# A change to a kernel

A Trainium2 kernel in raw Bass. Each change is traced through the code before it is run; then its result is given, and at the end why.

## The inputs

From the reference program:

~~~python
kernel_name = 'mk_macaron_d1_jaxref_r8_12f43a'
~~~

The reference program's inputs, by name, type and shape:

~~~text
L0_attn_x: float32 [8, 1024, 128]
L0_attn_w_q: float32 [128, 128]
L0_attn_w_k: float32 [128, 128]
L0_attn_w_v: float32 [128, 128]
L0_ffn_input_ids: int32 [2, 64]
L0_ffn_gate_w: float32 [16, 128]
L0_ffn_gate_b: float32 [16]
L0_ffn_w13: float32 [16, 128, 128]
L0_ffn_w2: float32 [16, 128, 64]
L0_ffn_w13_s: float32 [128, 128]
L0_ffn_w2_s: float32 [128, 64]
~~~

## The kernel

This version passes the check below. Parts that the changes do not touch are left out, as marked.

~~~python
from contextlib import ExitStack
import numpy as np
import concourse.bass as bass
from concourse import mybir
P = 128
B, M, D = 8, 1024, 128
INTER, NEXP, TOPK = 64, 16, 4
ROUTE_SCALE = 2.5
EPS = 1e-5
TILE = 512
NB = TILE // P
TILES = B * M // TILE
PAIRS = NEXP * INTER // P
UNITS = PAIRS + 1
QB = M // P
SCORE_SCALE = float(1.0 / np.sqrt(np.float32(D)))
MASKED = -3.0e38
SENTINEL, TAKEN = -3.0e38, 3.0e38
TINY = 1.0e-30
ROUTE = 15
PT_CHUNKS = 12
F32 = mybir.dt.float32
F32R = mybir.dt.float32r
ALU = mybir.AluOpType
ACT = mybir.ActivationFunctionType
AX_X = mybir.AxisListType.X
G_BANK, U_BANK, YT_BANK, CT_BANK, Y_BANK, T_BANK = (0, 1), (2, 3), 4, 5, 6, 7
PT_BANK, O_BANK, M_BANK = 4, 6, (5, 7)
STEP_ITEMS = [[("xnT", 0), ("xnT", 1)], [("qkv", 0), ("qkv", 1), ("qkv", 2)], [("qkv", 3), ("qkT", 0), ("qkv", 4)],
              [("qkv", 5), ("qkT", 1)], [("qkv", 6), ("qkv", 7)], [("qkT", 2)], [("qkT", 3)], []]
ITEMS = [item for step in STEP_ITEMS for item in step]
ROPE_BUFS = 4
EARLY = 2
COMB_LOADS = 2
def macaron(nc, x, w13T, w2T, wqkvT, gwT, gate_b, ident_d, mask_d, cos_d, sin_d, comb_d, out):
    x_v = x.rearrange("b (n p) d -> p (b n) d", p=P)
    out_v = out.rearrange("b (n p) d -> p (b n) d", p=P)
    with ExitStack() as ctx:
        def sb(name, shape, dt=F32):
            return ctx.enter_context(nc.sbuf_tensor(name, shape, dt))
        def sem(name):
            return ctx.enter_context(nc.semaphore(name))
        bank = ctx.enter_context(nc.psum_tensor("bank", [P, 8, 512], F32))
        X = sb("X", [P, (B + 1) * QB, D])
        ident = sb("ident", [P, P])
        w13_h = sb("w13_h", [P, UNITS * 2 - 1, P], F32R)
        w13_l = sb("w13_l", [P, UNITS * 2 - 1, P], F32R)
        w2_h = sb("w2_h", [P, UNITS, D], F32R)
        w2_l = sb("w2_l", [P, UNITS, D], F32R)
        wqkv_h = sb("wqkv_h", [P, 3 * D], F32R)
        wqkv_l = sb("wqkv_l", [P, 3 * D], F32R)
        gw_f = sb("gw_f", [P, NEXP])
        gw_hl = sb("gw_hl", [P, 2 * NEXP], F32R)
        gb = sb("gb", [P, NEXP])
        mask = sb("mask", [P, P], F32R)
        ident_r = sb("ident_r", [P, P], F32R)
        cos = sb("cos", [P, QB, 2, D])
        sin = sb("sin", [P, QB, 2, D])
        neg_half = sb("neg_half", [P, QB])
        stats = sb("stats", [P, QB, 6])
        mv = sb("mv", [P, QB, 2])
        var_eps = sb("var_eps", [P, QB])
        rstd = sb("rstd", [P, QB])
        xn = sb("xn", [P, QB, D])
        xh = [sb(f"xh{q}", [P, TILE], F32R) for q in range(2)]
        xl = [sb(f"xl{q}", [P, TILE], F32R) for q in range(2)]
        logit0 = sb("logit0", [P, NB, NEXP])
        near0 = sb("near0", [P, NB, NEXP])
        logit = sb("logit", [P, NB, NEXP])
        gsilu = sb("gsilu", [P, NB, NEXP])
        rlogit = sb("rlogit", [P, NB, NEXP])
        score = sb("score", [P, NB, NEXP])
        biased = sb("biased", [P, NB, NEXP + TOPK])
        top8 = sb("top8", [P, NB, 8])
        take = sb("take", [P, NB, 8])
        marked = sb("marked", [P, NB, NEXP + TOPK])
        chosen = sb("chosen", [P, NB, NEXP])
        wsel = sb("wsel", [P, NB, NEXP])
        wsum = sb("wsum", [P, NB])
        rsum = sb("rsum", [P, NB])
        comb = sb("comb", [P, NB, NEXP])
        combT = [sb(f"combT{q}", [NEXP, TILE]) for q in range(2)]
        h_h = [sb(f"h_h{k}", [P, TILE], F32R) for k in range(3)]
        h_l = [sb(f"h_l{k}", [P, TILE], F32R) for k in range(3)]
        qkv_both = sb("qkv_both", [P, 2, QB, 3 * D])
        qkv = [qkv_both[:, p, :, :] for p in range(2)]
        rope_c = [sb(f"rope_c{p}", [P, 2, D]) for p in range(ROPE_BUFS)]
        rope_s = [sb(f"rope_s{p}", [P, 2, D]) for p in range(ROPE_BUFS)]
        rot = [sb(f"rot{p}", [P, 2, D]) for p in range(ROPE_BUFS)]
        qkT = [sb(f"qkT{p}", [P, 2, 2, M], F32R) for p in range(2)]
        qkT_h = [qkT[p][:, 0, :, :] for p in range(2)]
        qkT_l = [qkT[p][:, 1, :, :] for p in range(2)]
        negmax = [sb(f"negmax{p}", [P, 1]) for p in range(2)]
        rowsum = [sb(f"rowsum{p}", [P, QB]) for p in range(2)]
        rrow = [sb(f"rrow{p}", [P, QB]) for p in range(2)]
        prob = [sb(f"prob{p}", [P, M]) for p in range(2)]
        probT = [sb(f"probT{p}", [P, QB, P]) for p in range(2)]
        comb_b = [qkT[q][:].bitcast(F32).rearrange("p a w m -> p (a w m)").rearrange("p (j t) -> p j t", t=TILE)
                  for q in range(2)]
        silu = [prob[q][:, 0:TILE] for q in range(2)]
        weighted = [prob[q][:, TILE:2 * TILE] for q in range(2)]
        h = [probT[q][:, 0:NB, :].rearrange("p a c -> p (a c)") for q in range(2)]
        yT = probT[0][:, NB:2 * NB, :].rearrange("p a c -> p (a c)")
        staged = qkv_both[:].rearrange("p a n d -> p (a n d)").rearrange("p (n c) -> p n c", c=P)
        parts, at = {}, 0
# ... lines 106 to 135 left out
        route_step = sem("route_step")
        combT_ready = sem("combT_ready")
        combT_done = sem("combT_done")
        gate_ready = sem("gate_ready")
        comb_written = sem("comb_written")
# ... lines 141 to 147 left out
        down_done = sem("down_done")
        yT_done = sem("yT_done")
        y_ready = sem("y_ready")
        x_done = sem("x_done")
# ... lines 152 to 176 left out
        early = slice(0, 2 * EARLY), slice(2 * EARLY, 2 * UNITS - 1)
        def wait(eng, s, n):
            if not isinstance(n, int) or n > 0:
                eng.wait_ge(s, n)
        def tile_blocks(T):
            return bass.ds(NB * T, NB)
        def ln_count(T):
            return T + 1 + ln_count.phase
        def ffn_phase(base):
            ln_count.phase = base // TILES
        block = ctx.enter_context(nc.Block())
        @block.sync
        def _(sp):
            def load(dst, src, s):
                sp.dma_start(dst, src).then_inc(s, 16)
            load(X[:, 0:NB, :], x_v[:, 0:NB, :], x_loaded[0])
            load(ident[:], ident_d, gate_loaded)
            load(gw_f[:], gwT, gate_loaded)
            load(gb[:], gate_b, gate_loaded)
# ... lines 196 to 200 left out
            def comb_rows(T, q):
                sp.wait_ge(combT_done, T + 1)
                sp.dma_start(comb_d[q], combT[q][:]).then_inc(comb_written, 16)
                sp.wait_ge(comb_written, 16 * (T + 1))
                src = comb_d[q].rearrange("(j a) t -> a j t", a=2)
                n = PAIRS // COMB_LOADS
                for g in range(COMB_LOADS):
                    for a in range(2):
                        sp.dma_start(comb_b[q][a * INTER:(a + 1) * INTER, n * g:n * (g + 1), :],
                                     src[a:a + 1, n * g:n * (g + 1), :].to_broadcast([INTER, n, TILE])
                                     ).then_inc(comb_loaded[g], 16)
            def store(t):
                sp.wait_ge(x_done, TILES + 1 + t)
                sp.dma_start(out_v[:, tile_blocks(t), :], X[:, tile_blocks(t), :]).then_inc(stored, 16)
            def ffn(base, stores):
                comb_rows(base, 0)
                if stores:
                    sp.wait_ge(scores_ready, B * QB)
                else:
                    load(wqkv_f, wqkvT, attn_loaded)
                    load(mask_f, mask_d, attn_loaded)
                    load(cos[:], cos_d, attn_loaded)
                    load(sin[:], sin_d, attn_loaded)
                comb_rows(base + 1, 1)
                with sp.Fori(0, TILES // 2 - 1) as k:
                    for q in range(2):
                        comb_rows(base + 2 * k + 2 + q, q)
                        if stores:
                            store(2 * k + q)
                if stores:
                    store(TILES - 2)
                    store(TILES - 1)
# ... lines 233 to 237 left out
        def _(pool):
# ... lines 239 to 243 left out
            def low_half(lo, f, hi, done):
                nc.gpsimd.tensor_tensor(lo, f, hi.bitcast(F32), ALU.subtract).then_inc(done, 1)
            def ffn_rstd(T):
                pool.wait_ge(var_done, ln_count(T))
                nc.gpsimd.tensor_tensor(rstd[:, 0:NB], var_eps[:, 0:NB], neg_half[:, 0:NB],
                                        ALU.pow).then_inc(rstd_done, 1)
            def ffn_tile(T, q, last):
                for j in range(UNITS):
                    g, k = (q + j) % 2, j % 3
                    if j == 0:
                        wait(pool, h_lo_done, UNITS * T)
                    elif j == PAIRS:
                        pool.wait_ge(h_lo_done, UNITS * T + j)
                    pool.wait_ge(h_hi_done, UNITS * T + j + 1)
                    if j < PAIRS:
                        low_half(h_l[k][:], h[g], h_h[k][:], h_lo_done)
                    else:
                        low_half(h_h[k][INTER:P, :], h[g][0:INTER, :], h_h[k][0:INTER, :], h_lo_done)
                    if j == 5 and not last:
                        ffn_rstd(T + 2)
            def ffn(base):
                ffn_phase(base)
                ffn_rstd(base)
                ffn_rstd(base + 1)
                if base == 0:
                    pool.wait_ge(w13_hi[1], 1)
                    low_half(w13_l[:, early[1], :], w13_f[:, early[1], :], w13_h[:, early[1], :], w13_split[1])
                    pool.wait_ge(w2_hi, 1)
                    low_half(w2_l[:], w2_f, w2_h[:], w2_split)
                ffn_tile(base, 0, False)
                if base == 0:
                    pool.wait_ge(h_lo_done, UNITS)
                    pool.wait_ge(wqkv_hi, 1)
                    low_half(wqkv_l[:], wqkv_f, wqkv_h[:], wqkv_split)
                with pool.Fori(0, TILES // 2 - 1) as k:
                    ffn_tile(base + 2 * k + 1, 1, False)
                    ffn_tile(base + 2 * k + 2, 0, False)
                ffn_tile(base + TILES - 1, 1, True)
                pool.wait_ge(h_lo_done, UNITS * (base + TILES))
            def attn_rstd(b):
                pool.wait_ge(a_var_done, b + 1)
                nc.gpsimd.tensor_tensor(rstd[:], var_eps[:], neg_half[:], ALU.pow).then_inc(a_rstd_done, 1)
            def rope(b, p, n):
                s = n % ROPE_BUFS
                pool.wait_ge(qkv_done, QB * b + n + 1)
                src = qkv[p][:, n, 0:2 * D].rearrange("p (w i e) -> p w i e", w=2, e=2)[:, :, :, ::-1]
                nc.gpsimd.tensor_tensor(rope_s[s][:].rearrange("p w (i e) -> p w i e", e=2), src,
                                        sin[:, n, :, :].rearrange("p w (i e) -> p w i e", e=2),
                                        ALU.mult).then_inc(rope_s_done, 1)
                pool.wait_ge(rope_s_done, QB * b + n + 1)
                pool.wait_ge(rope_c_done, QB * b + n + 1)
                wait(pool, qkT_ready, QB // 2 * b + (n - ROPE_BUFS) // 2 + 1)
                nc.gpsimd.tensor_tensor(rot[s][:], rope_c[s][:], rope_s[s][:], ALU.add).then_inc(rot_done, 1)
            def attn_prep(b, p):
                for n in range(QB):
                    rope(b, p, n)
                attn_rstd(b + 1)
            ffn(0)
            pool.wait_ge(attn_loaded, 16 * 4)
            attn_rstd(0)
            attn_prep(0, 0)
            with pool.Fori(0, B // 2 - 1) as k:
                attn_prep(2 * k + 1, 1)
                attn_prep(2 * k + 2, 0)
            attn_prep(B - 1, 1)
            ffn(TILES)
        @block.scalar
        def _(act):
            def copy(dst, src):
                return nc.scalar.activation(dst, src, ACT.Copy)
            def ffn_xh(T, q):
                act.wait_ge(xnT_ready, T + 1)
                copy(xh[q][:], bank[:, T_BANK, :]).then_inc(xh_done, 1)
            def ffn_gsilu(T):
                act.wait_ge(route_step, ROUTE * T + 4)
                nc.scalar.activation(gsilu[:], logit[:], ACT.Silu).then_inc(gsilu_done, 1)
            def ffn_combT(T, q):
                act.wait_ge(combT_ready, T + 1)
                wait(act, comb_written, 16 * (T - 1))
                copy(combT[q][:], bank[0:NEXP, CT_BANK, :]).then_inc(combT_done, 1)
            def ffn_silu(T, q, j):
                g = (q + j) % 2
                rows = P if j < PAIRS else INTER
                act.wait_ge(gate_ready, UNITS * T + j + 1)
                if j >= 2:
                    act.wait_ge(weighted_done, PAIRS * T + j - 1)
                elif j == 1:
                    wait(act, h_done, UNITS * T)
                else:
                    wait(act, weighted_done, PAIRS * T)
                nc.scalar.activation(silu[g][0:rows, :], bank[0:rows, G_BANK[g], :], ACT.Silu).then_inc(silu_done, 1)
            def ffn_h_hi(T, q, j):
                rows = P if j < PAIRS else INTER
                act.wait_ge(h_done, UNITS * T + j + 1)
                wait(act, down_done, UNITS * T + j - 2)
                copy(h_h[j % 3][0:rows, :], h[(q + j) % 2][0:rows, :]).then_inc(h_hi_done, 1)
            def ffn_yT(T):
                act.wait_ge(down_done, UNITS * (T + 1))
                wait(act, y_ready, T)
                copy(yT, bank[:, Y_BANK, :]).then_inc(yT_done, 1)
            def ffn_tile(T, q, first, last, start):
                if not last:
                    ffn_xh(T + 1, 1 - q)
                for j in range(UNITS):
                    if j == 6 and not last:
                        ffn_combT(T + 1, 1 - q)
                    ffn_silu(T, q, j)
                    if j >= 1:
                        ffn_h_hi(T, q, j - 1)
                    elif not first:
                        ffn_h_hi(T - 1, 1 - q, UNITS - 1)
                    if j == 2:
                        if not first:
                            ffn_yT(T - 1)
                        if not last:
                            ffn_gsilu(T + 1)
            def ffn(base):
                start = base == 0
                if start:
                    act.wait_ge(gate_loaded, 16 * 3)
                    copy(gw_hl[:, 0:NEXP], gw_f[:]).then_inc(gw_hi, 1)
                    act.wait_ge(w13_loaded[0], 16)
                    copy(w13_h[:, early[0], :], w13_f[:, early[0], :]).then_inc(w13_hi[0], 1)
                ffn_xh(base, 0)
                if start:
                    act.wait_ge(w13_loaded[1], 16)
                    copy(w13_h[:, early[1], :], w13_f[:, early[1], :]).then_inc(w13_hi[1], 1)
                ffn_gsilu(base)
                if start:
                    act.wait_ge(w2_loaded, 16)
                    copy(w2_h[:], w2_f).then_inc(w2_hi, 1)
                ffn_combT(base, 0)
                ffn_tile(base, 0, True, False, start)
                if start:
                    act.wait_ge(attn_loaded, 16 * 4)
                    copy(wqkv_h[:], wqkv_f).then_inc(wqkv_hi, 1)
                    copy(mask[:], mask_f).then_inc(consts_rounded, 1)
                    copy(ident_r[:], ident[:]).then_inc(consts_rounded, 1)
                with act.Fori(0, TILES // 2 - 1) as k:
                    ffn_tile(base + 2 * k + 1, 1, False, False, False)
                    ffn_tile(base + 2 * k + 2, 0, False, False, False)
                T = base + TILES - 1
                ffn_tile(T, 1, False, True, False)
                ffn_h_hi(T, 1, UNITS - 1)
                ffn_yT(T)
            def attn_item(item, b, p):
                kind, n = item
                m = M_BANK[ITEMS.index(item) % 2]
                if kind == "xnT":
                    act.wait_ge(a_xnT_ready, 2 * b + n + 1)
                    copy(xh[n][:], bank[:, m, :]).then_inc(a_xh_done, 1)
                elif kind == "qkv":
                    act.wait_ge(qkv_ready, QB * b + n + 1)
                    copy(qkv[p][:, n, :], bank[:, m, 0:3 * D]).then_inc(qkv_done, 1)
                else:
                    act.wait_ge(qkT_ready, QB // 2 * b + n + 1)
                    copy(qkT_h[p][:, :, 2 * P * n:2 * P * (n + 1)],
                         bank[:, m, :].rearrange("p (w c) -> p w c", w=2)).then_inc(qkT_h_done, 1)
            def attn_exp(b, p, i):
                s, w = i % 2, (i + 1) * P
                act.wait_ge(negmax_done, QB * b + i + 1)
                if i >= 2:
                    act.wait_ge(probT_ready, PT_CHUNKS * b + chunk_index(i - 2, 1) + 1)
                else:
                    wait(act, probT_ready, PT_CHUNKS * (b - 1) + chunk_index(QB - 2 + i, 1) + 1)
                nc.scalar.activation(prob[s][:, 0:w],
                                     bank[:, 2 * s:2 * s + 2, :].rearrange("p a c -> p (a c)")[:, 0:w],
                                     ACT.Exp, bias=negmax[s][:],
                                     accum_out=rowsum[p][:, i:i + 1]).then_inc(exp_done, 1)
            def attn_probT(b, i, c):
                s, m = i % 2, chunk_index(i, c)
                blocks = min(4, i + 1 - 4 * c)
                act.wait_ge(probT_ready, PT_CHUNKS * b + m + 1)
                if c == 0 and i >= 2:
                    act.wait_ge(pv_ready, QB * b + i - 1)
                elif c == 0:
                    wait(act, pv_ready, QB * (b - 1) + QB - 1 + i)
                copy(probT[s][:, 4 * c:4 * c + blocks, :].rearrange("p a c -> p (a c)"),
                     bank[:, PT_BANK, 0:blocks * P]).then_inc(probT_done, 1)
            def attn_batch(b, p, last):
                for i in range(QB):
                    items = [] if last else STEP_ITEMS[i]
                    attn_probT(b, i, 0)
                    for item in items[:1]:
                        attn_item(item, b + 1, 1 - p)
                    if i >= 4:
                        attn_probT(b, i, 1)
                    if i + 1 < QB:
                        attn_exp(b, p, i + 1)
                    elif not last:
                        attn_exp(b + 1, 1 - p, 0)
                    for item in items[1:]:
                        attn_item(item, b + 1, 1 - p)
            ffn(0)
            for item in ITEMS:
                attn_item(item, 0, 0)
            attn_exp(0, 0, 0)
            attn_batch(0, 0, False)
            with act.Fori(0, B // 2 - 1) as k:
                attn_batch(2 * k + 1, 1, False)
                attn_batch(2 * k + 2, 0, False)
            attn_batch(B - 1, 1, True)
            ffn(TILES)
        @block.vector
        def _(dve):
            def low_half(lo, f, hi, done):
                nc.vector.tensor_tensor(lo, f, hi.bitcast(F32), ALU.subtract).then_inc(done, 1)
            def ln_stats(blocks, first_block, done, at=0):
                for n in range(blocks):
                    ins = nc.vector.bn_stats(stats[:, at + n, :], X[:, bass.ds(first_block + n, 1), :].rearrange("p a d -> p (a d)"))
                ins.then_inc(done, 1)
            def ln_mean_var(blocks, count, mv_sem, var_sem):
                for n in range(blocks):
                    ins = nc.vector.bn_aggr(mv[:, n, :], stats[:, n, :])
                ins.then_inc(mv_sem, 1)
                dve.wait_ge(mv_sem, count)
                nc.vector.tensor_scalar_add(var_eps[:, 0:blocks], mv[:, 0:blocks, 1], EPS).then_inc(var_sem, 1)
            def ln_apply(blocks, first_block, done, at=0):
                for n in range(at, at + blocks):
                    ins = nc.vector.tensor_scalar(xn[:, n, :], X[:, bass.ds(first_block + n - at, 1), :].rearrange("p a d -> p (a d)"),
                                                  mv[:, n, 0:1], rstd[:, n:n + 1], ALU.subtract, ALU.mult)
                ins.then_inc(done, 1)
            def ffn_xl(T, q):
                dve.wait_ge(xh_done, T + 1)
                nc.vector.tensor_tensor(xl[q][:], bank[:, T_BANK, :], xh[q][:].bitcast(F32),
                                        ALU.subtract).then_inc(xl_done, 1)
            def ffn_logit(T):
                r = ROUTE * T
                dve.wait_ge(logits_ready, T + 1)
                nc.vector.reduce_sum(logit0[:], bank[:, T_BANK, 0:NB * 2 * NEXP].rearrange("p (n a e) -> p n e a", n=NB, a=2),
                                     AX_X).then_inc(route_step, 1)
                dve.wait_ge(route_step, r + 1)
                nc.vector.tensor_scalar(near0[:], logit0[:], -TINY, TINY, ALU.max, ALU.min).then_inc(route_step, 1)
                dve.wait_ge(route_step, r + 2)
                nc.vector.tensor_tensor(near0[:], near0[:], logit0[:], ALU.is_equal).then_inc(route_step, 1)
                dve.wait_ge(route_step, r + 3)
                nc.vector.scalar_tensor_tensor(logit[:], near0[:], 2 * TINY, logit0[:], ALU.mult, ALU.add).then_inc(route_step, 1)
            def ffn_recip(T):
                dve.wait_ge(route_step, ROUTE * T + 4)
                nc.vector.reciprocal(rlogit[:], logit[:]).then_inc(route_step, 1)
            def ffn_score(T):
                r = ROUTE * T
                dve.wait_ge(gsilu_done, T + 1)
                dve.wait_ge(route_step, r + 5)
                nc.vector.tensor_tensor(score[:], gsilu[:], rlogit[:], ALU.mult).then_inc(route_step, 1)
                dve.wait_ge(route_step, r + 6)
                nc.vector.tensor_tensor(biased[:, :, 0:NEXP], score[:],
                                        gb[:].rearrange("p (a e) -> p a e", a=1).to_broadcast([P, NB, NEXP]),
                                        ALU.add).then_inc(route_step, 1)
            def ffn_biased(T):
                dve.wait_ge(route_step, ROUTE * T + 7)
            def ffn_max(T):
                for n in range(NB):
                    ins = nc.vector.max(top8[:, n, :], biased[:, n, 0:NEXP])
                ins.then_inc(route_step, 1)
            def ffn_top(T):
                dve.wait_ge(route_step, ROUTE * T + 8)
                nc.vector.tensor_copy(take[:, :, 0:TOPK], top8[:, :, 0:TOPK]).then_inc(route_step, 1)
            def ffn_take(T):
                dve.wait_ge(route_step, ROUTE * T + 9)
            def ffn_mark(T):
                for n in range(NB):
                    ins = nc.vector.match_replace(marked[:, n, :], take[:, n, :], biased[:, n, :], TAKEN)
                ins.then_inc(route_step, 1)
            def ffn_comb(T):
                r = ROUTE * T
                dve.wait_ge(route_step, r + 10)
                nc.vector.tensor_tensor(chosen[:], marked[:, :, 0:NEXP], biased[:, :, 0:NEXP],
# ... lines 512 to 518 left out
                dve.wait_ge(route_step, r + 14)
                wait(dve, combT_ready, T)
                nc.vector.scalar_tensor_tensor(comb[:], wsel[:], ROUTE_SCALE,
                                               rsum[:].rearrange("p (n e) -> p n e", e=1).to_broadcast([P, NB, NEXP]),
                                               ALU.mult, ALU.mult).then_inc(route_step, 1)
            def ffn_weighted(T, q, j):
                dve.wait_ge(silu_done, UNITS * T + j + 1)
                dve.wait_ge(comb_loaded[j * COMB_LOADS // PAIRS], 32 * (T + 1))
                nc.vector.tensor_tensor(weighted[j % 2], silu[(q + j) % 2], comb_b[q][:, j, :], ALU.mult).then_inc(weighted_done, 1)
            def ffn_h(T, q, j):
                g = (q + j) % 2
                wait(dve, h_lo_done, UNITS * T + j - 1)
                if j < PAIRS:
                    dve.wait_ge(weighted_done, PAIRS * T + j + 1)
                    dve.wait_ge(up_ready, PAIRS * T + j + 1)
                    nc.vector.tensor_tensor(h[g], weighted[j % 2], bank[:, U_BANK[j % 2], :], ALU.mult).then_inc(h_done, 1)
                else:
                    dve.wait_ge(silu_done, UNITS * T + j + 1)
                    nc.vector.tensor_tensor(h[g][0:INTER, :], silu[g][0:INTER, :], bank[INTER:P, G_BANK[g], :],
                                            ALU.mult).then_inc(h_done, 1)
            def ffn_stats(T, Tx):
                ln_stats(NB, NB * Tx, stats_done)
            def ffn_mean_var(T):
                ln_mean_var(NB, ln_count(T), mv_done, var_done)
            def ffn_xn(T, Tx):
                dve.wait_ge(rstd_done, ln_count(T))
                wait(dve, xnT_ready, T)
                ln_apply(NB, NB * Tx, xn_done)
            def residual(T, Tx):
                dve.wait_ge(y_ready, T + 1)
                xt = X[:, tile_blocks(Tx), :]
                nc.vector.scalar_tensor_tensor(xt, bank[:, YT_BANK, :].rearrange("p (n d) -> p n d", n=NB), 0.5, xt,
                                               ALU.mult, ALU.add).then_inc(x_done, 1)
            def ffn_tile(T, Tx, q, first, last):
                for j in range(UNITS):
                    if not last:
                        if j == 3:
                            ffn_biased(T + 1)
                        elif j == 4:
                            ffn_take(T + 1)
                        elif j == 6:
                            dve.wait_ge(stats_done, ln_count(T + 2))
                    if j < PAIRS:
                        ffn_weighted(T, q, j)
                    if not last:
                        if j == 2:
                            ffn_recip(T + 1)
                        elif j == 3:
                            ffn_max(T + 1)
                        elif j == 4:
                            ffn_mark(T + 1)
                    ffn_h(T, q, j)
                    if not last:
                        if j == 0:
                            ffn_xl(T + 1, 1 - q)
                        elif j == 1:
                            ffn_logit(T + 1)
                        elif j == 2:
                            ffn_score(T + 1)
                        elif j == 3:
                            ffn_top(T + 1)
                        elif j == 4:
                            ffn_comb(T + 1)
                        elif j == 5:
                            ffn_stats(T + 2, Tx + 2)
                        elif j == 6:
                            ffn_mean_var(T + 2)
                        elif j == 7:
                            ffn_xn(T + 2, Tx + 2)
                    if j == 6 and not first:
                        residual(T - 1, Tx - 1)
            def ffn(base):
                ffn_phase(base)
                start = base == 0
                if start:
                    dve.wait_ge(x_loaded[0], 16)
                ffn_stats(base, 0)
                dve.wait_ge(stats_done, ln_count(base))
                ffn_mean_var(base)
                if start:
                    dve.wait_ge(gw_hi, 1)
                    low_half(gw_hl[:, NEXP:2 * NEXP], gw_f[:], gw_hl[:, 0:NEXP], gw_split)
                ffn_xn(base, 0)
                if start:
                    dve.wait_ge(w13_hi[0], 1)
                    low_half(w13_l[:, early[0], :], w13_f[:, early[0], :], w13_h[:, early[0], :], w13_split[0])
                ffn_xl(base, 0)
                if start:
                    dve.wait_ge(x_loaded[1], 16)
                ffn_stats(base + 1, 1)
                ffn_logit(base)
                dve.wait_ge(stats_done, ln_count(base + 1))
                ffn_recip(base)
                ffn_mean_var(base + 1)
                if start:
                    dve.wait_ge(consts_set, 4)
                ffn_score(base)
                ffn_xn(base + 1, 1)
                ffn_biased(base)
                ffn_max(base)
                ffn_top(base)
                ffn_take(base)
                ffn_mark(base)
                ffn_comb(base)
                ffn_tile(base, 0, 0, True, False)
                if start:
                    dve.wait_ge(x_loaded[2], 16)
                with dve.Fori(0, TILES // 2 - 1) as k:
                    ffn_tile(base + 2 * k + 1, 2 * k + 1, 1, False, False)
                    ffn_tile(base + 2 * k + 2, 2 * k + 2, 0, False, False)
                ffn_tile(base + TILES - 1, TILES - 1, 1, False, True)
                residual(base + TILES - 1, TILES - 1)
            def attn_item(item, b, p):
                kind, n = item
                m = M_BANK[ITEMS.index(item) % 2]
                if kind == "xnT":
                    dve.wait_ge(a_xh_done, 2 * b + n + 1)
                    nc.vector.tensor_tensor(xl[n][:], bank[:, m, :], xh[n][:].bitcast(F32),
                                            ALU.subtract).then_inc(a_xl_done, 1)
                elif kind == "qkv":
                    s = n % ROPE_BUFS
                    dve.wait_ge(qkv_done, QB * b + n + 1)
                    wait(dve, rot_done, QB * b + n - ROPE_BUFS + 1)
                    nc.vector.tensor_tensor(rope_c[s][:], qkv[p][:, n, 0:2 * D].rearrange("p (w d) -> p w d", w=2),
                                            cos[:, n, :, :], ALU.mult).then_inc(rope_c_done, 1)
                else:
                    dve.wait_ge(qkT_h_done, QB // 2 * b + n + 1)
                    cols = slice(2 * P * n, 2 * P * (n + 1))
                    nc.vector.tensor_tensor(qkT_l[p][:, :, cols], bank[:, m, :].rearrange("p (w c) -> p w c", w=2),
                                            qkT_h[p][:, :, cols].bitcast(F32), ALU.subtract).then_inc(qkT_l_done, 1)
            def attn_max(b, i):
                s, w = i % 2, (i + 1) * P
                wait(dve, exp_done, QB * b + i - 1)
                dve.wait_ge(scores_ready, QB * b + i + 1)
                nc.vector.reduce_max(negmax[s][:], bank[:, 2 * s:2 * s + 2, :].rearrange("p a c -> p (a c)")[:, 0:w],
                                     AX_X, negate=True).then_inc(negmax_done, 1)
            def attn_rrow(b, p, i):
                dve.wait_ge(exp_done, QB * b + i + 1)
                nc.vector.reciprocal(rrow[p][:, i:i + 1], rowsum[p][:, i:i + 1]).then_inc(rrow_done, 1)
            def attn_residual(b, p, i):
                dve.wait_ge(rrow_done, QB * b + i + 1)
                dve.wait_ge(pv_ready, QB * b + i + 1)
                xb = X[:, bass.ds(QB * b + i, 1), :].rearrange("p a d -> p (a d)")
                nc.vector.scalar_tensor_tensor(xb, bank[:, O_BANK, 0:D], rrow[p][:, i:i + 1], xb,
                                               ALU.mult, ALU.add).then_inc(attn_done, 1)
            def attn_stats(b):
                dve.wait_ge(a_stats_done, 2 * b + 2)
            def attn_ln(b, part):
                if part < 2:
                    ln_stats(NB, QB * b + NB * part, a_stats_done, NB * part)
                elif part == 2:
                    ln_mean_var(QB, b + 1, a_mv_done, a_var_done)
                else:
                    half = part - 3
                    dve.wait_ge(a_rstd_done, b + 1)
                    wait(dve, a_xnT_ready, 2 * (b - 1) + half + 1)
                    ln_apply(NB, QB * b + NB * half, a_xn_done, NB * half)
            def attn_batch(b, p, first, last):
                for i in range(QB):
                    if i >= 1:
                        attn_residual(b, p, i - 1)
                    elif not first:
                        attn_residual(b - 1, 1 - p, QB - 1)
                    if i == 5 and not last:
                        attn_stats(b + 2)
                    if i + 1 < QB:
                        attn_max(b, i + 1)
                    elif not last:
                        attn_max(b + 1, 0)
                    attn_rrow(b, p, i)
                    if not last:
                        for item in STEP_ITEMS[i]:
                            attn_item(item, b + 1, 1 - p)
                        if i >= 3:
                            attn_ln(b + 2, i - 3)
            ffn(0)
            dve.wait_ge(attn_loaded, 16 * 4)
            dve.wait_ge(x_done, TILES)
            def attn_row_ln(b):
                for part in range(5):
                    if part == 2:
                        attn_stats(b)
                    attn_ln(b, part)
            attn_row_ln(0)
            for item in ITEMS:
                attn_item(item, 0, 0)
            attn_row_ln(1)
            attn_max(0, 0)
            attn_batch(0, 0, True, False)
            with dve.Fori(0, B // 2 - 1) as k:
                attn_batch(2 * k + 1, 1, False, False)
                attn_batch(2 * k + 2, 0, False, False)
            attn_batch(B - 1, 1, False, True)
            attn_residual(B - 1, 1, QB - 1)
            dve.wait_ge(attn_done, B * QB)
            ffn(TILES)
        @block.tensor
        def _(pe):
            def mm(dst, lhsT, rhs, start, stop):
                return nc.tensor.matmul(dst, lhsT, rhs, start=start, stop=stop)
            def mm3(dst, lh, ll, rh, rl, start=True, stop=True):
                mm(dst, lh, rh, start, False)
                mm(dst, lh, rl, False, False)
                return mm(dst, ll, rh, False, stop)
            def ffn_xnT(T):
                pe.wait_ge(xn_done, ln_count(T))
                wait(pe, route_step, ROUTE * (T - 1) + 1)
                for n in range(NB):
                    ins = nc.tensor.transpose(bank[:, T_BANK, n * P:(n + 1) * P], xn[:, n, :], ident[:])
                ins.then_inc(xnT_ready, 1)
            def ffn_logits(T, q):
                pe.wait_ge(xl_done, T + 1)
                for n in range(NB):
                    blk, at = slice(n * P, (n + 1) * P), 2 * NEXP * n
                    mm(bank[:, T_BANK, at:at + 2 * NEXP], xh[q][:, blk], gw_hl[:], True, False)
                    ins = mm(bank[:, T_BANK, at:at + NEXP], xl[q][:, blk], gw_hl[:, 0:NEXP], False, True)
                ins.then_inc(logits_ready, 1)
            def ffn_combT(T):
                pe.wait_ge(route_step, ROUTE * (T + 1))
                wait(pe, combT_done, T)
                for n in range(NB):
                    ins = nc.tensor.transpose(bank[0:NEXP, CT_BANK, n * P:(n + 1) * P], comb[:, n, :], ident[:])
                ins.then_inc(combT_ready, 1)
            def ffn_y(T):
                pe.wait_ge(yT_done, T + 1)
                wait(pe, x_done, T)
                for n in range(NB):
                    ins = nc.tensor.transpose(bank[:, YT_BANK, n * P:(n + 1) * P], yT[:, n * P:(n + 1) * P], ident[:])
                ins.then_inc(y_ready, 1)
            def ffn_up(T, q, j):
                g, c = (q + j) % 2, j % 2
                if j == 1:
                    wait(pe, h_done, UNITS * T)
                else:
                    wait(pe, silu_done, UNITS * T + j - 1)
                mm3(bank[:, G_BANK[g], :], w13_h[:, 2 * j, :], w13_l[:, 2 * j, :], xh[q][:], xl[q][:]).then_inc(gate_ready, 1)
                if j < PAIRS:
                    if j >= 2:
                        pe.wait_ge(h_done, UNITS * T + j - 1)
                    else:
                        wait(pe, h_done, UNITS * (T - 1) + PAIRS - 1 + j)
                    mm3(bank[:, U_BANK[c], :], w13_h[:, 2 * j + 1, :], w13_l[:, 2 * j + 1, :],
                        xh[q][:], xl[q][:]).then_inc(up_ready, 1)
            def ffn_down(T, j):
                pe.wait_ge(h_lo_done, UNITS * T + j + 1)
                if j == 0:
                    wait(pe, yT_done, T)
                Y, k = bank[:, Y_BANK, :], j % 3
                if j < PAIRS:
                    mm(Y, w2_h[:, j, :], h_h[k][:], j == 0, False)
                    mm(Y, w2_l[:, j, :], h_h[k][:], False, False)
                    ins = mm(Y, w2_h[:, j, :], h_l[k][:], False, False)
                else:
                    mm(Y, w2_h[:, j, :], h_h[k][:], False, False)
                    ins = mm(Y, w2_l[:, j, :], h_h[k][:], False, True)
                ins.then_inc(down_done, 1)
            def ffn_tile(T, q, first, last, start):
                if not last:
                    ffn_xnT(T + 1)
                for j in range(UNITS):
                    if start and j == EARLY:
                        pe.wait_ge(w13_split[1], 1)
                        pe.wait_ge(w2_split, 1)
                    ffn_up(T, q, j)
                    if first and j == 0:
                        ffn_combT(T)
                    if j >= 2:
                        ffn_down(T, j - 2)
                    elif not first:
                        ffn_down(T - 1, UNITS - 2 + j)
                    if j == 1 and not last:
                        ffn_logits(T + 1, 1 - q)
                    if j == 3 and not first:
                        ffn_y(T - 1)
                    if j == 5 and not last:
                        ffn_combT(T + 1)
            def ffn(base):
                ffn_phase(base)
                start = base == 0
                if start:
                    pe.wait_ge(gate_loaded, 16 * 3)
                ffn_xnT(base)
                if start:
                    pe.wait_ge(gw_split, 1)
                ffn_logits(base, 0)
                if start:
                    pe.wait_ge(w13_split[0], 1)
                ffn_tile(base, 0, True, False, start)
                with pe.Fori(0, TILES // 2 - 1) as k:
                    ffn_tile(base + 2 * k + 1, 1, False, False, False)
                    ffn_tile(base + 2 * k + 2, 0, False, False, False)
                T = base + TILES - 1
                ffn_tile(T, 1, False, True, False)
                ffn_down(T, UNITS - 2)
                ffn_down(T, UNITS - 1)
                ffn_y(T)
            def attn_item(item, b, p):
                kind, n = item
                at = ITEMS.index(item)
                m = M_BANK[at % 2]
                kind2, n2 = ITEMS[at - 2]
                if at < 2:
                    wait(pe, qkT_l_done, QB // 2 * (b - 1) + n2 + 1)
                elif kind2 == "xnT":
                    pe.wait_ge(a_xl_done, 2 * b + n2 + 1)
                elif kind2 == "qkv":
                    pe.wait_ge(qkv_done, QB * b + n2 + 1)
                else:
                    pe.wait_ge(qkT_l_done, QB // 2 * b + n2 + 1)
                if kind == "xnT":
                    pe.wait_ge(a_xn_done, 2 * b + n + 1)
                    for a in range(NB):
                        ins = nc.tensor.transpose(bank[:, m, a * P:(a + 1) * P], xn[:, NB * n + a, :], ident[:])
                    ins.then_inc(a_xnT_ready, 1)
                elif kind == "qkv":
                    a, blk = n // NB, slice(n % NB * P, (n % NB + 1) * P)
                    pe.wait_ge(a_xl_done, 2 * b + a + 1)
                    mm3(bank[:, m, 0:3 * D], xh[a][:, blk], xl[a][:, blk], wqkv_h[:], wqkv_l[:]).then_inc(qkv_ready, 1)
                else:
                    pe.wait_ge(rot_done, QB * b + 2 * n + 2)
                    for a in range(2):
                        for w in range(2):
                            c = w * 2 * P + a * P
                            ins = nc.tensor.transpose(bank[:, m, c:c + P], rot[(2 * n + a) % ROPE_BUFS][:, w, :], ident[:])
                    ins.then_inc(qkT_ready, 1)
            def attn_scores(b, p, i):
                s = i % 2
                pe.wait_ge(qkT_l_done, QB // 2 * b + i // 2 + 1)
                wait(pe, exp_done, QB * b + i - 1)
                qs = slice(i * P, (i + 1) * P)
                for c in range(1 + i // 4):
                    k0, k1 = 512 * c, min(512 * (c + 1), (i + 1) * P)
                    dst = bank[:, 2 * s + c, 0:k1 - k0]
                    diag = c == i // 4
                    ins = mm3(dst, qkT_h[p][:, 0, qs], qkT_l[p][:, 0, qs], qkT_h[p][:, 1, k0:k1], qkT_l[p][:, 1, k0:k1],
                              True, not diag)
                    if diag:
                        ins = mm(bank[:, 2 * s + c, k1 - k0 - P:k1 - k0], ident_r[:], mask[:], False, True)
                ins.then_inc(scores_ready, 1)
            def attn_probT(b, i, c):
                s, m = i % 2, chunk_index(i, c)
                if c == 0:
                    pe.wait_ge(exp_done, QB * b + i + 1)
                wait(pe, probT_done, PT_CHUNKS * b + m)
                blocks = min(4, i + 1 - 4 * c)
                for a in range(blocks):
                    k0 = (4 * c + a) * P
                    ins = nc.tensor.transpose(bank[:, PT_BANK, a * P:(a + 1) * P], prob[s][:, k0:k0 + P], ident[:])
                ins.then_inc(probT_ready, 1)
            def attn_pv(b, p, i):
                s = i % 2
                wait(pe, attn_done, QB * b + i)
                for kb in range(i + 1):
                    if kb % 4 == 0:
                        pe.wait_ge(probT_done, PT_CHUNKS * b + chunk_index(i, kb // 4) + 1)
                    ins = mm(bank[:, O_BANK, 0:D], probT[s][:, kb, :], qkv[p][:, kb, 2 * D:3 * D], kb == 0, kb == i)
                ins.then_inc(pv_ready, 1)
            def attn_batch(b, p, last):
                for i in range(QB):
                    if i + 1 < QB:
                        attn_scores(b, p, i + 1)
                    elif not last:
                        attn_scores(b + 1, 1 - p, 0)
                    items = [] if last else STEP_ITEMS[i]
                    attn_probT(b, i, 0)
                    for item in items[:1]:
# ... lines 885 to 904 left out
def chunk_index(i, c):
    c = min(c, i // 4)
    return i if i < 4 else 4 + 2 * (i - 4) + c
def rope_tables():
    f = np.float32
    i = np.arange(D // 2, dtype=f)
    theta = np.power(f(10000.0), (f(-2.0) * (i - f(1.0)) / f(D)).astype(f)).astype(f)
    ang = (np.arange(M, dtype=f)[:, None] * theta[None, :]).astype(f).astype(np.float64)
    c = np.repeat(np.cos(ang).astype(f), 2, axis=1)
    s = np.repeat(np.sin(ang).astype(f), 2, axis=1)
    s[:, 1::2] *= -1
    scale = np.array([SCORE_SCALE, 1.0])[:, None]
    return [(t.reshape(QB, P, 1, D).astype(np.float64) * scale).astype(f).transpose(1, 0, 2, 3) for t in (c, s)]
def kernel(**inputs):
# ... lines 919 to 930 left out
    arrays = {
        "x": a["L0_attn_x"], "w13T": w13T, "w2T": w2T, "wqkvT": wqkvT, "gwT": a["L0_ffn_gate_w"].T,
        "gate_b": np.tile(a["L0_ffn_gate_b"].reshape(1, NEXP), (P, 1)),
        "ident": np.eye(P, dtype=np.float32), "mask": mask, "cos": cos, "sin": sin,
    }
    arrays = {f"in_{k}": np.ascontiguousarray(v) for k, v in arrays.items()}
    nc = bacc.Bacc("TRN2", target_bir_lowering=False, num_devices=1)
    args = [nc.dram_tensor(k, v.shape, mybir.dt.from_np(v.dtype), kind="ExternalInput").ap() for k, v in arrays.items()]
    args.append(nc.dram_tensor("comb_rows", (2, NEXP, TILE), F32, kind="Internal").ap())
    args.append(nc.dram_tensor("out_x", (B, M, D), F32, kind="ExternalOutput").ap())
# ... lines 941 to 944 left out
~~~

## The check

Each version is built for the chip and then run in the instruction-level simulator with its race detector on. The run must end, and the outputs must be finite and agree with the reference within bounds. A version can fail by a data race, a semaphore race, a deadlock, NaN or inf, wrong values, a read of memory that it has not written, or a refusal by the build. The simulator fills memory that was never written with NaN and refuses most reads of bytes that still belong to an earlier tile.

## Change 1, to the kernel above

~~~diff
--- before.py
+++ after.py
@@ -24,12 +24,13 @@
 ALU = mybir.AluOpType
 ACT = mybir.ActivationFunctionType
 AX_X = mybir.AxisListType.X
-G_BANK, U_BANK, YT_BANK, CT_BANK, Y_BANK, T_BANK = (0, 1), (2, 3), 4, 5, 6, 7
+G_BANK, U_BANK, YT_BANK, Y_BANK, T_BANK = (0, 1), (2, 3), 4, (5, 6), 7
 PT_BANK, O_BANK, M_BANK = 4, 6, (5, 7)
 STEP_ITEMS = [[("xnT", 0), ("xnT", 1)], [("qkv", 0), ("qkv", 1), ("qkv", 2)], [("qkv", 3), ("qkT", 0), ("qkv", 4)],
               [("qkv", 5), ("qkT", 1)], [("qkv", 6), ("qkv", 7)], [("qkT", 2)], [("qkT", 3)], []]
 ITEMS = [item for step in STEP_ITEMS for item in step]
 ROPE_BUFS = 4
+LAG = 3
 EARLY = 2
 COMB_LOADS = 2
 def macaron(nc, x, w13T, w2T, wqkvT, gwT, gate_b, ident_d, mask_d, cos_d, sin_d, comb_d, out):
@@ -320,7 +321,7 @@
             def ffn_combT(T, q):
                 act.wait_ge(combT_ready, T + 1)
                 wait(act, comb_written, 16 * (T - 1))
-                copy(combT[q][:], bank[0:NEXP, CT_BANK, :]).then_inc(combT_done, 1)
+                copy(combT[q][:], bank[0:NEXP, T_BANK, :]).then_inc(combT_done, 1)
             def ffn_silu(T, q, j):
                 g = (q + j) % 2
                 rows = P if j < PAIRS else INTER
@@ -337,10 +338,10 @@
                 act.wait_ge(h_done, UNITS * T + j + 1)
                 wait(act, down_done, UNITS * T + j - 2)
                 copy(h_h[j % 3][0:rows, :], h[(q + j) % 2][0:rows, :]).then_inc(h_hi_done, 1)
-            def ffn_yT(T):
+            def ffn_yT(T, q):
                 act.wait_ge(down_done, UNITS * (T + 1))
                 wait(act, y_ready, T)
-                copy(yT, bank[:, Y_BANK, :]).then_inc(yT_done, 1)
+                copy(yT, bank[:, Y_BANK[q], :]).then_inc(yT_done, 1)
             def ffn_tile(T, q, first, last, start):
                 if not last:
                     ffn_xh(T + 1, 1 - q)
@@ -352,11 +353,10 @@
                         ffn_h_hi(T, q, j - 1)
                     elif not first:
                         ffn_h_hi(T - 1, 1 - q, UNITS - 1)
-                    if j == 2:
-                        if not first:
-                            ffn_yT(T - 1)
-                        if not last:
-                            ffn_gsilu(T + 1)
+                    if j == 2 and not last:
+                        ffn_gsilu(T + 1)
+                    if j == LAG and not first:
+                        ffn_yT(T - 1, 1 - q)
             def ffn(base):
                 start = base == 0
                 if start:
@@ -385,7 +385,7 @@
                 T = base + TILES - 1
                 ffn_tile(T, 1, False, True, False)
                 ffn_h_hi(T, 1, UNITS - 1)
-                ffn_yT(T)
+                ffn_yT(T, 1)
             def attn_item(item, b, p):
                 kind, n = item
                 m = M_BANK[ITEMS.index(item) % 2]
@@ -722,7 +722,7 @@
                 return mm(dst, ll, rh, False, stop)
             def ffn_xnT(T):
                 pe.wait_ge(xn_done, ln_count(T))
-                wait(pe, route_step, ROUTE * (T - 1) + 1)
+                wait(pe, combT_done, T)
                 for n in range(NB):
                     ins = nc.tensor.transpose(bank[:, T_BANK, n * P:(n + 1) * P], xn[:, n, :], ident[:])
                 ins.then_inc(xnT_ready, 1)
@@ -735,9 +735,8 @@
                 ins.then_inc(logits_ready, 1)
             def ffn_combT(T):
                 pe.wait_ge(route_step, ROUTE * (T + 1))
-                wait(pe, combT_done, T)
                 for n in range(NB):
-                    ins = nc.tensor.transpose(bank[0:NEXP, CT_BANK, n * P:(n + 1) * P], comb[:, n, :], ident[:])
+                    ins = nc.tensor.transpose(bank[0:NEXP, T_BANK, n * P:(n + 1) * P], comb[:, n, :], ident[:])
                 ins.then_inc(combT_ready, 1)
             def ffn_y(T):
                 pe.wait_ge(yT_done, T + 1)
@@ -759,11 +758,11 @@
                         wait(pe, h_done, UNITS * (T - 1) + PAIRS - 1 + j)
                     mm3(bank[:, U_BANK[c], :], w13_h[:, 2 * j + 1, :], w13_l[:, 2 * j + 1, :],
                         xh[q][:], xl[q][:]).then_inc(up_ready, 1)
-            def ffn_down(T, j):
+            def ffn_down(T, q, j):
                 pe.wait_ge(h_lo_done, UNITS * T + j + 1)
                 if j == 0:
-                    wait(pe, yT_done, T)
-                Y, k = bank[:, Y_BANK, :], j % 3
+                    wait(pe, yT_done, T - 1)
+                Y, k = bank[:, Y_BANK[q], :], j % 3
                 if j < PAIRS:
                     mm(Y, w2_h[:, j, :], h_h[k][:], j == 0, False)
                     mm(Y, w2_l[:, j, :], h_h[k][:], False, False)
@@ -773,7 +772,7 @@
                     ins = mm(Y, w2_l[:, j, :], h_h[k][:], False, True)
                 ins.then_inc(down_done, 1)
             def ffn_tile(T, q, first, last, start):
-                if not last:
+                if not first and not last:
                     ffn_xnT(T + 1)
                 for j in range(UNITS):
                     if start and j == EARLY:
@@ -782,13 +781,14 @@
                     ffn_up(T, q, j)
                     if first and j == 0:
                         ffn_combT(T)
-                    if j >= 2:
-                        ffn_down(T, j - 2)
+                        ffn_xnT(T + 1)
+                    if j >= LAG:
+                        ffn_down(T, q, j - LAG)
                     elif not first:
-                        ffn_down(T - 1, UNITS - 2 + j)
+                        ffn_down(T - 1, 1 - q, UNITS - LAG + j)
                     if j == 1 and not last:
                         ffn_logits(T + 1, 1 - q)
-                    if j == 3 and not first:
+                    if j == 4 and not first:
                         ffn_y(T - 1)
                     if j == 5 and not last:
                         ffn_combT(T + 1)
@@ -809,8 +809,8 @@
                     ffn_tile(base + 2 * k + 2, 0, False, False, False)
                 T = base + TILES - 1
                 ffn_tile(T, 1, False, True, False)
-                ffn_down(T, UNITS - 2)
-                ffn_down(T, UNITS - 1)
+                for j in range(UNITS - LAG, UNITS):
+                    ffn_down(T, 1, j)
                 ffn_y(T)
             def attn_item(item, b, p):
                 kind, n = item
~~~

### Trace

1. The hunks in order.
 - Constants: `CT_BANK` goes. `Y_BANK` becomes (5, 6), `YT_BANK` stays 4, `T_BANK` stays 7, and `LAG = 3` is new.
 - ACT `ffn_combT`: reads bank 7 instead of 5.
 - ACT `ffn_yT(T, q)`: reads `Y_BANK[q]`.
 - ACT `ffn_tile`: `ffn_yT` moves from j=2 (before gsilu) to j=3.
 - ACT tail: `ffn_yT(T, 1)`.
 - PE `ffn_xnT`: the wait on `route_step` becomes `wait(pe, combT_done, T)`.
 - PE `ffn_combT`: writes bank 7 and loses its `combT_done` wait.
 - PE `ffn_down(T, q, j)`: writes `Y_BANK[q]`; its `yT_done` wait drops from T to T-1.
 - PE `ffn_tile`: in the first tile xnT(T+1) follows combT(T) at j=0; downs lag 3 units; `ffn_y` moves to j=4.
 - PE tail: three downs remain after the loop.

2. Bank 7 now carries three results per tile. Can any two overlap? For tile 1 the order is as follows.
 - xnT(1) writes, then ACT `ffn_xh` reads after `xnT_ready` 2.
 - DVE `ffn_xl` reads after `xh_done` 2, and PE `ffn_logits` writes after `xl_done` 2. Both readers are finished by then.
 - DVE `reduce_sum` reads after `logits_ready` 2 and is route step 1.
 - PE `ffn_combT(1)` writes after `route_step` 30, which includes that reduction.
 - ACT copies after `combT_ready` 2 and raises `combT_done` to 2.
 - xnT(2) waits `combT_done` 2.

 The chain is closed at both ends. The removed waits are implied: `combT_done` T means combT(T-1) ran after `route_step` 15*T, and PE `ffn_combT(T)` follows xnT(T), which already held `combT_done` T.

3. Is there a cycle in the first tile, where xnT(1) needs ACT's combT copy? ACT issues `ffn_combT(base, 0)` before `ffn_tile`, whose first act is `ffn_xh(base+1)`. PE issues up(0), combT(0), then xnT(1). Up(0) at T=0 has only nonpositive waits; at T=16 it needs `silu_done` 143 and `h_done` 142, both met by the first phase. combT(0) needs `route_step` 15, from DVE before its `ffn_tile`. The copy runs, `combT_done` is 1 and xnT(1) proceeds. Silu(0) comes after xh(1), and nothing before it on PE needs silu(0). xn(1) is written by DVE before the tile and stays, because `ffn_xn(2)` waits `xnT_ready` 2. No cycle.

4. A middle tile, T=5. PE starts with xnT(6), needing `combT_done` 6: ACT's combT(5) at tile 4, j=6. That copy needs PE combT(5) at tile 4, j=5, and `comb_written` 64, the rows of tile 3. xnT(6) also needs xn(6), from DVE tile 4, j=7, through Pool's rstd after j=5. Pool's `ffn_rstd(6)` needs DVE `ffn_mean_var`, which precedes `residual` in j=6. None of these wait on tile 5.

5. Three h_h slots with lag 3: is one overwritten early, or does ACT stall? `ffn_h_hi` waits `down_done` UNITS*T+j-2, so unit j-3 is consumed before slot j%3 is rewritten. UNITS is 9, so slots run on across tiles. At ACT iteration j+1, h_hi(j) needs down(j-3), which PE issues at iteration j, after up(j). Example j=5: down(2) at PE j=5 needs `h_lo_done` for unit 2, from h_hi(2) in ACT iteration 3; up(5) needs h(3) and silu(3), and h(3) needs lo(1). All are earlier. Pool's h_l write waits on the same h_hi, so it inherits the down wait. Unit 8's second half, `h_h[2][64:128]`, likewise follows down(5).

6. The tile edge, T=1. PE j=0, 1, 2 issue down(0, units 6, 7, 8) with q index 0, bank 5; tile 0's earlier downs had q=0 as well. Unit 8's h_hi is ACT tile 1, j=0. h_hi(1,0) needs `down_done` 7, met by PE j=0; h_hi(1,2) in ACT j=3 needs 9, met by PE j=2. Then ACT `ffn_yT(0, 0)` needs `down_done` 9 and reads bank 5. ACT's gsilu(2) at j=2 needs route step 4 of tile 2, from logits(2) at PE j=1; this does not pass through yT. PE y(0) at j=4 needs `yT_done` 1 from ACT j=3, whose silu(3) needs up(3), already issued. DVE residual at j=6 waits `y_ready` 1. Every edge points backward.

7. Does the looser `yT_done` T-1 protect Y? Down(2,0) goes to bank 5 and waits `yT_done` 1, which is yT(0), the last reader of bank 5. Down(1,0) goes to bank 6 and skips its wait at 0; that bank had no earlier FFN user. Down(T) and yT(T-1) sit in different banks, so ACT's read does not meet PE's write. The Trainium skill on PSUM makes a bank shared by two engines at once an error; here parity keeps them apart. Unit 0 starts the group, and no other matmul enters that bank until the group ends, so its written-bits survive. The SBUF yT buffer still waits `y_ready`.

8. The last tile, T=15, q=1: downs 0..5 inside the loop, 6..8 after, y(14) at j=4, y(15) at the end. Counts reach 144 and `ffn_yT(T, 1)` reads bank 6, matching tile parity. Inside `Fori` the waits are symbolic; the smallest, T-1 at T=1, is 0.

9. Phase borders. Attention writes bank 5 first; its last FFN reader, yT(14), is behind `yT_done` 15, waited in y(14). Attention's bank 7 write follows combT(15)'s copy: `combT_done` 16 leads to SP's rows, `comb_loaded`, DVE weighted, h, lo and down(15) on PE. Bank 6's first attention use follows y(15), which waits `yT_done` 16. On return, DVE enters `ffn(TILES)` after `attn_done` 64, and pv on PE follows scores that waited `qkT_l_done`; banks 5 and 7 are drained, and bank 6's last read is a counted residual. xnT(16) waits `combT_done` 16, already held. Part of PE's `attn_batch` is left out; the diff does not touch it.

10. SP's stores: comb_rows(18), store(0), comb_rows(19). Store(0) waits the residual of tile 16, in DVE tile 17 at j=6, while comb_rows(19) serves tile 19. combT(19) needs `comb_written` 288, rows 16 and 17. No loop forms.

11. Operands: the copy from `bank[0:NEXP, T_BANK, :]` starts at partition 0 on ACT, and the transpose writes the same rows, all 512 columns, before the read. No new buffer is added. The riskiest access is the combT transpose into bank 7, closed by `route_step` ROUTE*(T+1) before and `combT_done` after. The forecast is a pass.

Verdict before the run: it passes the check (chance of passing: 93 in 100).

### Result

The version passed the check.

## Why change 1 passed

A near version deadlocked:

~~~text
DeadlockException: Deadlock detected!
simulate(): machine quiescent with 54 timeline(s) still parked — deadlock:
  core 0 I-2101: parked on SemWait { wait: SyncWait { sync_type: semaphore, id: 138, ant_name: Some("silu_done"), wait_mode: sem_ge_imm, wait_value: Some(1), wait_reg: None }, receive_overhead_ns: 11 }
  core 0 I-212: parked on SemWait { wait: SyncWait { sync_type: semaphore, id: 141, ant_name: Some("h_hi_done"), wait_mode: sem_ge_imm, wait_value: Some(1), wait_reg: None }, receive_overhead_ns: 35 }
[cut]
~~~

From that version to this one:

~~~diff
--- before.py
+++ after.py
@@ -773,5 +773,5 @@
                 ins.then_inc(down_done, 1)
             def ffn_tile(T, q, first, last, start):
-                if not last:
+                if not first and not last:
                     ffn_xnT(T + 1)
                 for j in range(UNITS):
@@ -782,4 +782,5 @@
                     if first and j == 0:
                         ffn_combT(T)
+                        ffn_xnT(T + 1)
                     if j >= LAG:
                         ffn_down(T, q, j - LAG)
~~~

Bank 7 now holds xnT, the logits and combT, so xnT(T+1) may not overwrite it until ACT has copied combT(T); `wait(pe, combT_done, T)` in `ffn_xnT` enforces that. The easiest break is the first tile. There combT(0) is issued by PE inside `ffn_tile` itself, after up(0), so an xnT(1) at the head of that tile would wait for a copy of something PE had not yet issued. `if not first and not last` skips the head call, and `ffn_xnT(T + 1)` after `ffn_combT(T)` restores it at j=0.

The near version kept `if not last`. PE stopped at xnT(1) on `combT_done` 1, and up(0) behind it never issued. Since combT(0) never issues, ACT stops at `combT_ready` 1 in `ffn_combT(base, 0)`, ahead of both `ffn_xh(1)` and silu(0). That fits the parked waits on `silu_done` 1, likely DVE's first `ffn_weighted`, and on `h_hi_done` 1, likely Pool's first low half in `ffn_tile`; the message names neither the engines nor, before the cut, PE's own wait.

Later tiles of each phase are safe at the head, because combT(T) was issued at j=5 of the tile before. The deciding rule is from the code: PE's stream is in order, so a wait must not depend on a later instruction of that stream.

On a chip. No chip run of this version is shown, and a pass in the simulator leaves that open.

The trace in hindsight. The forecast was right. Step 3 decided it: it asked for a cycle in the first tile and followed up(0), combT(0), the ACT copy and xnT(1) in that order, which is the order the near version lacked. Step 4 covers the later tiles, with combT(5) issued in tile 4 at j=5. Recounted values hold: `silu_done` 143 and `h_done` 142 at T=16, `route_step` 30, `comb_written` 64 and 288, `down_done` 7 and 9. The pass agrees with steps 5 to 7 on the lag of 3 and the two Y banks. Step 9 noted that part of `attn_batch` is left out, and its argument rests on printed waits.

To carry over. When two results come to share a PSUM bank and a producer gains a wait on the other's evacuation, check in the peeled first iteration that the awaited transpose is issued earlier on the same engine's stream, not only in the steady loop.
